# A change to a kernel

A Trainium2 kernel in raw Bass. Each change is traced through the code before it is run; then its result is given, and at the end why.

## The inputs

From the reference program:

~~~python
kernel_name = 'mk_gnn_resnorm_d4_gnn_r32_20a787'
~~~

The reference program's inputs, by name, type and shape:

~~~text
x: float32 [6250, 64]
src: int32 [100000]
dst: int32 [100000]
edge_attr_32: float32 [100000, 32]
edge_type_2: int32 [100000]
L0_gnn_relation_emb: float32 [2, 64]
L0_gnn_att_w: float32 [128, 1]
L0_gnn_att_b: float32 [1]
L0_gnn_W_w: float32 [64, 64]
L0_gnn_W_b: float32 [64]
L1_gnn_W_std: float32 [64, 64]
L1_gnn_a_src_std: float32 [64]
L1_gnn_a_dst_std: float32 [64]
L1_gnn_b_std: float32 [64]
L1_gnn_W_skip: float32 [128, 64]
L1_gnn_a_src_skip: float32 [64]
L1_gnn_a_dst_skip: float32 [64]
L1_gnn_b_skip: float32 [64]
L2_gnn_Wq: float32 [64, 64]
L2_gnn_bq: float32 [64]
L2_gnn_Wk: float32 [64, 64]
L2_gnn_bk: float32 [64]
L2_gnn_Wf: float32 [64, 64]
L2_gnn_bf: float32 [64]
L3_gnn_Wq: float32 [3, 64, 64]
L3_gnn_Wk: float32 [3, 64, 64]
L3_gnn_Wv: float32 [3, 64, 64]
L3_gnn_Wo: float32 [3, 64, 64]
L3_gnn_We: float32 [3, 32, 4]
L3_gnn_Wem: float32 [3, 160, 32]
L3_gnn_bem: float32 [3, 32]
L3_gnn_gn: float32 [3, 64]
L3_gnn_bn: float32 [3, 64]
L3_gnn_ge: float32 [3, 32]
L3_gnn_be: float32 [3, 32]
~~~

## The kernel

This version passes the check below. Parts that the changes do not touch are left out, as marked.

~~~python
from contextlib import ExitStack, contextmanager
import math
import numpy as np
import concourse.bass as bass
from concourse import mybir
F32 = mybir.dt.float32
I32 = mybir.dt.int32
BF16 = mybir.dt.bfloat16
F32R = mybir.dt.float32r
ALU = mybir.AluOpType
ACT = mybir.ActivationFunctionType
AX = mybir.AxisListType
P = 128
N, E, D, DE, NH = 6250, 100000, 64, 32, 4
C = -(-N // P)
NP = P * C
K = 28
# ... lines 18 to 22 left out
REP = 4
# ... lines 24 to 27 left out
class Link:
    def __init__(self, eng, sem, base=0):
        self.eng, self.sem, self.base, self.n = eng, sem, base, 0
# ... lines 31 to 36 left out
class Signals(dict):
    def __init__(self, nc, ctx, prefix, names, pairs):
        self.all = []
        for n in names.split():
            self[n] = ctx.enter_context(nc.semaphore(prefix + n))
            self.all.append(self[n])
        for n in pairs.split():
            self[n] = [ctx.enter_context(nc.semaphore(f"{prefix}{n}{i}")) for i in range(2)]
            self.all += self[n]
# ... lines 46 to 68 left out
class Phase:
    def __init__(self, nc, ctx):
        self.nc, self.ctx, self.opened, self.sems = nc, ctx, ExitStack(), []
# ... lines 72 to 80 left out
    def psum(self, name, shape):
        return self.ctx.enter_context(self.nc.psum_tensor(f"{name}_{self.nc.next_id()}", shape, F32))
# ... lines 83 to 105 left out
    return bass.IndirectOffsetOnAxis(ap=ap, axis=0)
def bc(ap, n):
    return ap.unsqueeze(len(ap.shape)).to_broadcast([*ap.shape, n])
def mid(ap, n):
    return ap.unsqueeze(1).to_broadcast([ap.shape[0], n, ap.shape[1]])
# ... lines 111 to 120 left out
    return (work, later), (halves, dict(pairs=[P, 2, K, P]))
def start(nc, g, a):
    with phase(nc) as ph:
# ... lines 124 to 128 left out
        banks = ph.psum("banks", [P, 8, 512])[:]
        g.key = ph.sbuf("key", [P, KT])
        g.ones = ph.sbuf("ones", [P, P])
        g.before, g.after = ph.sbuf("before", [P, P]), ph.sbuf("after", [P, P])
        ph.now = ph.block(drained=False)
        ready = prepare(nc, g, a, ph, banks, work, halves, later["b_rows"])
        layer0_edges(nc, g, a, ph, banks, later, ready)
def prepare(nc, g, a, ph, banks, tiles, halves, b_rows):
# ... lines 137 to 164 left out
    ps_hist, ps_cum, ps_tot, ps_w = (banks[:, i] for i in range(2, 6))
# ... lines 166 to 186 left out
    def _(act):
        act.wait_ge(s["zeros_set"], 1)
        act.dma_start(g.d_b64[0:EP, :].rearrange("(p k) w -> p (k w)", p=P).rearrange("p (r x) -> p r x", x=1568),
                      mid(zeros[:], KT * D // 1568)).then_inc(s["b_zeroed"], 16)
        for r in range(REP):
            act.dma_start(g.d_acc[r][0:2 * NP, :].rearrange("(p k) w -> p (k w)", p=P)
                          .rearrange("p (r x) -> p r x", x=1568),
                          mid(zeros[:], 2 * C * D // 1568)).then_inc(s["acc_zeroed"], 16)
# ... lines 195 to 209 left out
    def _(gp):
        gp.iota(iota_i[:], [[1, P]], base=0, channel_multiplier=0).then_inc(s["pool_link"], 1)
        gp.iota(pcol_i[:], [[0, 1]], base=0, channel_multiplier=1).then_inc(s["pool_link"], 1)
        gp.iota(ncol_i[:], [[P, C]], base=0, channel_multiplier=1).then_inc(s["pool_link"], 1)
        gp.iota(row_i[:], [[1, C]], base=0, channel_multiplier=C).then_inc(s["pool_link"], 1)
        gp.iota(kpos, [[1, KT]], base=0, channel_multiplier=KT).then_inc(s["pool_link"], 1)
# ... lines 216 to 221 left out
    def _(v):
        link = Link(v, s["dve_link"])
# ... lines 224 to 238 left out
        with v.Fori(0, LOOPS) as t:
            for b in range(2):
                cols = bass.ds((2 * t + b) * K, K)
# ... lines 242 to 256 left out
        nc.vector.tensor_copy(sums[:, 0], count[:]).then_inc(s["ready"], 1)
# ... lines 258 to 283 left out
        for part, ids in enumerate((hi_f, lo_f)):
# ... lines 285 to 312 left out
        nc.vector.tensor_scalar(bnd[:, 5:6], bnd[:, 4:5], -1.0, BIG, ALU.add, ALU.mult).then_inc(s["ready"], 1)
# ... lines 314 to 318 left out
    def _(pe):
# ... lines 320 to 332 left out
        pe.wait_ge(s["ready"], 1)
# ... lines 334 to 340 left out
        pe.wait_ge(s["ready"], 2)
# ... lines 342 to 347 left out
def layer0_edges(nc, g, a, ph, banks, tiles, ready):
# ... lines 349 to 351 left out
    SG_BANKS = len(SG)
# ... lines 353 to 356 left out
    b_rows, pairs, earlier, sums = (tiles[n] for n in "b_rows pairs earlier sums".split())
# ... lines 358 to 368 left out
    dot = ph.sbuf("dot", [P, C])
    prime = ph.sbuf("prime", [1, 2 * REP])
    ps_key, ps_sum, ps_same = (banks[:, 0], banks[:, 1]), banks[:, 2:2 + SG_BANKS], (banks[:, 6], banks[:, 7])
# ... lines 372 to 376 left out
    def _(sp):
# ... lines 378 to 380 left out
        with sp.Fori(0, LOOPS) as t:
            for b in range(2):
                cols = bass.ds((2 * t + b) * K, K)
                sp.wait_ge(s["b_turned"], 2 * t + b + 1)
                sp.dma_start(b_rows[:, 1 - b], edge_rows_after(g.d_b64, K)[:, cols, :]).then_inc(s["b_loaded"][1 - b], 16)
    @block.vector
    def _(v):
        nc.vector.memset(ps_same[0][:, 0:MASK_ROWS * K], 0.0)
        nc.vector.memset(mask_rows(ps_same[1])[:, :, 0:1], 0.0).then_inc(s["zeros_set"], 1)
# ... lines 390 to 405 left out
        with v.Fori(0, LOOPS) as t:
            for b in range(2):
                chunk = 2 * t + b
                link = Link(v, s["dve_link"], chunk * LINKS)
                cols = bass.ds(chunk * K, K)
                v.wait_ge(s["pairs_used"][b], t + 1)
                nc.vector.tensor_copy(key_f[:, b], g.key[:, cols]).then_inc(s["keys_f"], 1)
                v.wait_ge(s["keys_f"], chunk + 1)
                for i, (k0, k1) in enumerate(KG):
                    v.wait_ge(s["keys_turned"], len(KG) * chunk + i + 1)
                    pr = nc.vector.tensor_tensor(
                        pairs[:, b, k0:k1, :], ps_key[i % 2][:].rearrange("p (k e) -> p k e", e=P),
                        bc(key_f[:, b, k0:k1], P), ALU.is_equal)
# ... lines 419 to 421 left out
                link(nc.vector.scalar_tensor_tensor(first, g.seed[:, 0:D], g.same[:, bass.ds(chunk * K, 1)], first,
                                                    ALU.mult, ALU.add))
                for f0, f1 in SPREAD:
                    part = flat(b_f[:, b, f0:f1, :])
                    last = nc.vector.tensor_tensor_scan(part, ps_same[b][:, 0:MASK_ROWS * K], part, 0.0,
                                                        ALU.mult, ALU.add)
                last.then_inc(s["spread_done"][b], 1)
                v.wait_ge(s["spread_done"][b], t + 1)
# ... lines 430 to 432 left out
                for k0, k1 in KG:
                    last = nc.vector.tensor_tensor(earlier[:, k0:k1, :], pairs[:, b, k0:k1, :],
                                                   mid(g.after[:], k1 - k0), ALU.mult)
# ... lines 436 to 445 left out
    def _(pe):
        for b in range(2):
            pe.sem_inc(s["pairs_used"][b], 1)
        with pe.Fori(0, LOOPS) as t:
            for b in range(2):
# ... lines 451 to 461 left out
                pe.wait_ge(s["spread_done"][b], t + 1)
# ... lines 463 to 469 left out
    def _(act):
        act.sem_inc(s["sums_copied"], 1)
        act.sem_inc(s["b_turned"], 1)
        def turn_b(chunk, b, loads):
            nc.scalar.copy(mask_rows(ps_same[b])[:, :, 1:], mid(g.same[:, bass.ds(chunk * K + 1, K - 1)], MASK_ROWS))
# ... lines 475 to 479 left out
        act.wait_ge(ready["first_rows"], 16 * K)
# ... lines 481 to 493 left out
    def _(gp):
# ... lines 495 to 497 left out
        gp.wait_ge(ready["b_zeroed"], 16)
        gp.wait_ge(ready["firsts_ready"], 1)
        gp.wait_ge(ready["loaded"], 16 * 7)
# ... lines 501 to 503 left out
        gp.wait_ge(ready["acc_zeroed"], 16 * 2 * REP)
# ... lines 505 to 517 left out
                                          compute_op=ALU.add).then_inc(added[b][r], 16)
        for r in range(REP):
            for b in range(2):
                gp.wait_ge(added[b][r], 16 * (PER * LOOPS + 1))
        gp.wait_ge(s["x_spread"], 16 * C)
# ... lines 523 to 529 stand in the diff
KF_RING = 3
AHEAD = 2
# ... lines 532 to 539 stand in the diff
assert SETS * SET == C
def edge_tiles(kind, update=False, clear=None, **_):
    X = COLS.get(kind, 0)
    multi_kind = kind == "multi"
    H = NH if multi_kind else 1
    R = D + 2 * H
    TW = {"gat": D + 2, "dot": 2 * D, "multi": 2 * D + DE if update else 2 * D}[kind]
    BW = {"gat": 1, "dot": D, "multi": D + DE if update else D}[kind]
    EW = DE if kind == "multi" else 1
    tiles = dict(b_f=[P, 2, BW, K], values=[P, 2, R, K], state=[P, K, R], e_rows=[P, 2, K, EW],
                 e_T=[P, K // 4 if kind == "multi" else 1, P], sq=[P, K, EW],
                 zeros=[P, 96])
    tiles.update(mx=[D + H, P + 1], sm=[D + H, P + 1], fac=[D + H, 2, P])
    if kind == "multi":
        tiles.update(em_rows=[P, 1, K, EW], em_out=[P, K, EW])
# ... lines 555 to 565 stand in the diff
        self.keys = ph.sbuf("keys", [P, X, P])
        self.member = ph.sbuf("member", [P, X, SET])
        if self.wide:
            self.hot = ph.sbuf("hot", [P, 2, X // 2, SETS, P], F32R)
            self.pair = ph.sbuf("pair", [P, 2, SETS, KF, SET], F32R)
        else:
            self.hot = ph.sbuf("hot", [P, 2, X, SETS, P], F32R)
            self.pair = g.pair
def step_keys(g, X, step):
    return g.d_key[bass.ds(((step - 1) * PICKED + PICKED - X) * P, X * P)].partition_broadcast(P)
def load_first_keys(nc, g, sp, pk):
    sp.dma_start(pk.keys[:], step_keys(g, pk.X, pk.first + 1)).then_inc(pk.s["keys_loaded"], 16)
def one_hots(nc, g, act, pk, n, place, first=False):
# ... lines 579 to 581 left out
    for j in range(SETS):
        last = nc.scalar.activation(pk.hot[:, place, :, j, :], pk.keys[:], ACT.Abs,
                                    bias=g.row[:, j * SET:j * SET + 1], scale=-1.0)
    last.then_inc(pk.s["hot_link"], 1)
def one_hots_end(nc, act, pk, n, place):
    X = pk.X
    act.wait_ge(pk.s["hot_link"], n)
    for i0, i1 in ((0, X // 2), (X // 2, X)):
        part = pk.hot[:, place, i0:i1].rearrange("p x s e -> p (x s e)")
        last = nc.scalar.activation(part, part, ACT.Relu, bias=1.0, scale=-1.0)
    last.then_inc(pk.s["hot_made"], 1)
def half_hots(nc, g, act, pk, n, m, first=False):
    if not first:
        act.wait_ge(pk.s["cols_done"], pk.X * (n - 2) + 2 * (m + 1))
    act.wait_ge(pk.s["keys_loaded"], 16 * n)
    for j in range(SETS):
        last = nc.scalar.activation(pk.hot[:, m, :, j, :], pk.keys[:, 2 * m:2 * m + 2, :], ACT.Abs,
                                    bias=g.row[:, j * SET:j * SET + 1], scale=-1.0)
    last.then_inc(pk.s["hot_link"], 1)
    act.wait_ge(pk.s["hot_link"], 2 * (n - 1) + m + 1)
    part = pk.hot[:, m].rearrange("p x s e -> p (x s e)")
    nc.scalar.activation(part, part, ACT.Relu, bias=1.0, scale=-1.0).then_inc(pk.s["hot_made"], 1)
def split_set(nc, g, v, pk, j, heads, part):
    link = Link(v, pk.s["pair_link"], j)
    link(nc.vector.tensor_scalar(heads.bitcast(I32), part.bitcast(I32), HIGH, None, ALU.bitwise_and))
    nc.vector.tensor_copy(pk.pair[:, 0, j].rearrange("p w c -> p c w"), heads)
    nc.vector.tensor_tensor(pk.pair[:, 1, j].rearrange("p w c -> p c w"), part, heads,
                            ALU.subtract).then_inc(pk.s["pairs_made"], 1)
    v.wait_ge(pk.s["pairs_made"], j + 1)
# ... lines 611 to 617 stand in the diff
    table = {"gat": g.d_t66, "dot": g.d_t128, "multi": g.d_t160 if update else g.d_t128}[kind]
    TW = table.shape[1]
    v0 = TW - D if kind != "gat" else 0
    k0 = TW - 2 * D
    spread = {"gat": g.d_b1, "dot": g.d_b64, "multi": g.d_b96 if update else g.d_b64}[kind]
    BW = spread.shape[1]
    seed0 = D + 1 if kind == "gat" else 0
    states = g.d_e72 if kind == "multi" else g.d_e66
    multi = kind == "multi"
    EW = DE if multi else 1
    G4 = K // 4
    HALVES = ((0, 4), (4, G4))
    wide_rows = kind != "gat"
    MR = SPREAD_ROWS if wide_rows else 1
    PARTS = 1
    HEAD_ROWS = D // NH
    HF = D // H
    if multi:
# ... lines 636 to 645 stand in the diff
                   "b_loaded b_turned spread_done mask_ready q_first q_done carried em_first em_spread factors_wide states_done states_turned zeros_set "
                   "states_half tails_wide tails_turned join_link tails_shifted tails_exp tails_joined tails_given stored "
                   "first_link",
                   "idx_ready e_loaded gathered rows_used e_ready e_stored em_loaded em_stored", "edge_")
    rows = rows["rows"]
    b_f, values, state, e_rows, e_T, sq, zeros = (tiles[n] for n in "b_f values state e_rows e_T sq zeros".split())
    dot = kind == "dot"
    if dot:
        b_rows = g.h[:, 0:K, :]
        lent = views(flat(g.proj[:]), dict(prod=[P, K, D], found=[P, KF, SET]))
        prod, found = lent["prod"], lent["found"]
    else:
        b_rows, prod = tiles["b_rows"], tiles["prod"]
    idx = ph.sbuf("idx", [P, 2, K], I32)
    given = ph.sbuf("given", [P, FZ])
    carry = ph.sbuf("carry", [P, D]) if kind != "gat" else None
# ... lines 662 to 671 left out
    wide = ph.sbuf("tail_maxima", [P, FZ])
    mx, sm, fac = (tiles[n] for n in "mx sm fac".split())
    if X:
        picks, keys, hot, member = pk.s, pk.keys[:], pk.hot, pk.member
        if not dot:
            found = tiles["found"]
        HB = 2 if dot else 1
        AH, AT = pk.ahead, pk.first
# ... lines 680 to 688 stand in the diff
    weights = ps_w[:, 0:H * K].rearrange("p (h k) -> p h k", k=K)
    keep_z = ps_w[:, H * K:2 * H * K].rearrange("p (h k) -> p h k", k=K)
    keep = flat(ps_keep)[:, 0:(H * FR if multi else FR) * K].rearrange("p (f k) -> p f k", k=K)
    ps_t, ps_b = banks[:, 3, 0:2 * P], banks[:, 3, 2 * P:2 * P + 2 * FZ]
    THIRDS = [(i, q, min(q + 3, G4)) for i, q in enumerate(range(0, G4, 3))]
    def product(i, q0, q1):
        return ps_both[:, i, 0:(q1 - q0) * (16 + P)].rearrange("p (q x) -> p q x", x=16 + P)
    em_rows, em_out = (tiles[n] for n in ("em_rows", "em_out")) if multi else (None, None)
# ... lines 697 to 708 left out
    def _(sp):
        if multi:
            sp.dma_start(w_cat[:], a["w_cat"]).then_inc(s["loaded"], 16)
            if not update:
                sp.dma_start(g.d_em[EP:EP + K, :], g.d_edge[0:K, :]).then_inc(s["em_stored"][1], 16)
            if update:
                sp.dma_start(gs[:], a["e_norm"].partition_broadcast(P)).then_inc(s["loaded"], 16)
        for n in range(2, 2 if not X else 3 if dot else AH + 4):
            sp.wait_ge(picks["hot_made"], HB * (n - 1))
            sp.dma_start(keys, step_keys(g, X, n + AT)).then_inc(picks["keys_loaded"], 16)
        if clear is not None:
            sp.wait_ge(s["zeros_set"], 1)
        sp.wait_ge(ready["spread_done"], 16 * C)
        if update:
# ... lines 723 to 727 left out
        def one(t, b, more):
            chunk = 2 * t + b
            cols = bass.ds(chunk * K, K)
            if multi:
                if update:
                    sp.wait_ge(s["e_stored"][b], 16 * (t + 1))
                sp.sem_inc(s["sp_steps"], 1)
                sp.dma_start(e_rows[:, b], edge_rows(g.d_edge)[:, cols, :]).then_inc(s["e_loaded"][b], 16)
            sp.wait_ge(s["b_turned"], chunk + 2)
            sp.dma_start(b_rows[:], edge_rows_after(spread, 2 * K)[:, cols, :]).then_inc(s["b_loaded"], 16)
            if update:
                sp.sem_inc(s["sp_steps"], 1)
                sp.wait_ge(s["norm_filled"], chunk + 1)
                sp.dma_start(em_rows[:, 0], edge_rows_after(g.d_em, K)[:, cols, :]).then_inc(s["em_loaded"][0], 16)
            if X and more:
                sp.sem_inc(s["sp_steps"], 1)
                if dot:
                    sp.wait_ge(picks["hot_made"], 2 * (chunk + 2))
                    sp.dma_start(keys, step_keys(g, X, chunk + 3 + AT)).then_inc(picks["keys_loaded"], 16)
                else:
                    sp.wait_ge(picks["hot_made"], chunk + AH + 3)
                    sp.dma_start(keys, step_keys(g, X, chunk + AH + 4 + AT)).then_inc(picks["keys_loaded"], 16)
            if clear is not None:
                sp.dma_start(edge_rows(clear)[:, cols, :], mid(zeros[:], K)).then_inc(s["e_stored"][b], 16)
            if kind == "dot":
                sp.dma_start(edge_rows(g.d_edge)[:, cols, :],
                             edge_rows(a["edge_pad"])[:, cols, :]).then_inc(s["e_stored"][b], 16)
        pairs(sp, one)
        if multi and not update:
            sp.wait_ge(s["em_stored"][1], 16)
        if update:
            sp.wait_ge(s["em_loaded"][0], 16 * (CHUNKS + 1))
        if kind == "dot" or clear is not None:
# ... lines 761 to 763 left out
    def _(gp):
        def gather(t, b, columns):
# ... lines 766 to 768 left out
            for k in range(columns):
                gp.indirect_dma_start(rows[:, b, k, :], None, table[:, :],
# ... lines 771 to 777 left out
        gp.wait_ge(ready["spread_done"], 16 * C)
        gp.wait_ge(ready["seeded"], 16)
# ... lines 780 to 782 left out
    def _(act):
# ... lines 784 to 787 left out
        def widen_mask(start):
            nc.scalar.copy(same_w[:, :, 1:], mid(g.same[:, bass.ds(start + 1, K - 1)], MR)).then_inc(s["mask_ready"], 1)
# ... lines 790 to 795 left out
        def save_product(chunk, cols):
# ... lines 797 to 802 left out
            act.dma_start(edge_rows(g.d_em)[:, cols, :], em_out[:]).then_inc(s["em_stored"][0], 16)
# ... lines 804 to 807 left out
        for n in range(2, AH + 3 if X and not dot else 2):
            one_hots(nc, g, act, pk, n, n % 2, n == 2)
            one_hots_end(nc, act, pk, n, n % 2)
        for b in range(2):
            if update:
                act.dma_start(prime[0:1, 2 + b:3 + b], g.d_x[0:1, 0:1]).then_inc(s["e_stored"][b], 16)
# ... lines 814 to 820 stand in the diff
            half_hots(nc, g, act, pk, 2, 0)
# ... lines 822 to 830 stand in the diff
                act.wait_ge(s["pre_ready"], chunk + 1)
                nc.scalar.activation(norm, norm, ACT.Gelu_apprx_tanh).then_inc(s["gelu_done"], 1)
                act.wait_ge(s["centred"], chunk + 1)
                nc.scalar.activation(sq[:], norm, ACT.Square).then_inc(s["squared"], 1)
                act.wait_ge(s["var_ready"], chunk + 1)
# ... lines 836 to 838 left out
                act.dma_start(edge_rows(g.d_edge)[:, cols, :], e_rows[:, b]).then_inc(s["e_stored"][b], 16)
            if wide_rows:
                act.wait_ge(s["q_done"], chunk + 1)
                widen_mask((chunk + 1) * K)
            if multi:
                copy_logits(chunk)
            if X and not dot and more:
# ... lines 846 to 850 left out
            nc.scalar.activation(first_f[:], factors[:, 0, :, 0], ACT.Exp).then_inc(s["exps_done"], 1)
            for h in range(H):
                wide = nc.scalar.activation(keep[:, h * FR:(h + 1) * FR, 1:], mid(factors[:, 0, h, 1:], FR), ACT.Exp)
            wide.then_inc(s["factors_wide"], 1)
            if multi:
# ... lines 856 to 863 stand in the diff
                act.wait_ge(s["spread_done"], (PARTS + 1) * (chunk + 1) + 1)
            if update:
                act.wait_ge(s["em_first"], chunk + 2)
            turn_b(chunk + 2, b)
            act.wait_ge(s["stored"], 16 * (chunk + 1))
# ... lines 869 to 873 left out
            act.dma_start(edge_rows(states)[:, cols, :], state[:]).then_inc(s["stored"], 16)
            if dot and more:
                half_hots(nc, g, act, pk, chunk + 3, 0)
# ... lines 877 to 880 left out
        for b in range(2):
            if update:
                act.wait_ge(s["e_stored"][b], 16 * (LOOPS + 1))
        if multi:
            act.wait_ge(s["em_stored"][0], 16 * (CHUNKS + 1))
    @block.tensor
    def _(pe):
# ... lines 888 to 898 stand in the diff
                                              start=(j, part) == (0, 0), stop=(j, part) == (SETS - 1, 1))
                mm.then_inc(picks["cols_done"], 1)
        def wide_columns(n, first=False):
            for i in range(X):
                pe.wait_ge(picks["hot_made"], 2 * (n - 1) + i // 2 + 1)
                if not first or i >= 2:
                    pe.wait_ge(picks["cols_taken"], X * (n - 1) + i - 1)
                for h in range(2):
                    for j in range(SETS):
                        for part in range(2):
                            mm = nc.tensor.matmul(ps_cols[i][:, h], hot[:, i // 2, i % 2, j, :],
                                                  flat(pk.pair[:, part, j, h * HALF:(h + 1) * HALF, :]),
                                                  start=(j, part) == (0, 0), stop=(j, part) == (SETS - 1, 1))
                mm.then_inc(picks["cols_done"], 1)
        if dot:
            pe.wait_ge(picks["pairs_made"], SETS)
# ... lines 915 to 919 left out
            pe.wait_ge(picks["cols_taken"], X * CHUNKS)
        elif X:
            pe.wait_ge(picks["pairs_made"], SETS)
# ... lines 923 to 928 left out
        def join_tails():
# ... lines 930 to 932 left out
            nc.tensor.transpose(ps_t[0:FZ, 0:P], g.tail[:, 0:FZ], g.ident[:])
            nc.tensor.transpose(ps_t[0:FZ, P:2 * P], wide[:], g.ident[:]).then_inc(s["tails_turned"], 1)
            pe.wait_ge(s["tails_joined"], 1)
            nc.tensor.transpose(ps_b[:, 0:FZ], sm[:, 0:P], g.ident[0:FZ, 0:FZ])
            nc.tensor.transpose(ps_b[:, FZ:2 * FZ], mx[:, 0:P], g.ident[0:FZ, 0:FZ]).then_inc(s["tails_given"], 1)
# ... lines 938 to 940 left out
        pe.wait_ge(s["loaded"], 16 * (2 if update else 1))
# ... lines 942 to 949 left out
        def sums(chunk, b, round_):
# ... lines 951 to 961 left out
            for i, (q0, q1) in enumerate(HALVES):
                mm = nc.tensor.matmul(ps_em[:, i, 0:(q1 - q0) * P], g.ident[:], rows[:, b, 4 * q0:4 * q1, 0:DE],
                                      start=False, stop=True)
            mm.then_inc(s["pre_ready"], 1)
        with pe.Fori(0, LOOPS) as t:
            for b in range(2):
                chunk = 2 * t + b
                if update:
# ... lines 970 to 983 left out
    LINKS = {"gat": 6, "dot": 12, "multi": 17 if update else 11}[kind] + (1 + X if dot else 3 if X else 0)
    @block.vector
    def _(v):
        def wide_take(n, buf, i, link):
            if i == 0:
                link(nc.vector.tensor_tensor(member[:], mid(g.iota[:, 0:SET], X),
                                             bc(g.in_set[:, n + AT - 1, PICKED - X:], SET), ALU.is_equal))
            v.wait_ge(picks["cols_done"], X * (n - 1) + i + 1)
            nc.vector.tensor_tensor(found.rearrange("p (h w) c -> p h w c", h=2),
                                    ps_cols[i].rearrange("p h (w c) -> p h w c", c=SET),
                                    member[:, i].unsqueeze(1).unsqueeze(1).to_broadcast([P, 2, HALF, SET]),
                                    ALU.mult).then_inc(picks["cols_taken"], 1)
            v.wait_ge(picks["cols_taken"], X * (n - 1) + i + 1)
# ... lines 997 to 1003 stand in the diff
                nc.vector.tensor_tensor(found[:, i - i0], ps_cols[i].rearrange("p (w c) -> p w c", c=SET),
                                        mid(member[:, i], TW), ALU.mult).then_inc(picks["cols_taken"], 1)
            v.wait_ge(picks["cols_taken"], X * (n - 1) + i1)
            link(nc.vector.tensor_reduce(rows[:, buf, at + i0:at + i1, :], found[:, 0:i1 - i0], AX.X, ALU.add))
# ... lines 1008 to 1011 left out
        if dot:
            link = Link(v, s["first_link"])
            for i in range(X):
                wide_take(1, 0, i, link)
        if not X or dot:
            v.wait_ge(ready["spread_done"], 16 * C)
            v.wait_ge(ready["seeded"], 16)
        if clear is not None:
# ... lines 1020 to 1029 stand in the diff
        v.sem_inc(s["em_copied"], 1)
        v.wait_ge(s["state_init"], 1)
        if update:
            v.wait_ge(s["loaded"], 32)
        def spread_value(chunk, b, start, before):
            v.wait_ge(s["b_turned"], chunk + 1)
            first = b_f[:, b, :, 0]
# ... lines 1037 to 1045 stand in the diff
            first = b_f[:, b, 0:D, 0]
            nc.vector.scalar_tensor_tensor(first, carry[:], g.same[:, bass.ds(chunk * K, 1)], first,
                                           ALU.mult, ALU.add).then_inc(s["q_first"], 1)
            v.wait_ge(s["q_first"], chunk + 1)
            v.wait_ge(s["mask_ready"], chunk + 1)
        def spread_q(b, i):
            for f0 in range(0, HEAD_ROWS, MR):
                last = nc.vector.tensor_tensor_scan(ps_q[:, f0 * K:(f0 + MR) * K], ps_same[:, 0:MR * K],
# ... lines 1054 to 1061 left out
        def first_em(chunk, b, before):
            v.wait_ge(s["b_turned"], chunk + 1)
            first = b_f[:, b, D:, 0]
            nc.vector.scalar_tensor_tensor(first, before, g.same[:, bass.ds(chunk * K, 1)], first,
                                           ALU.mult, ALU.add).then_inc(s["em_first"], 1)
        def spread_em(chunk, b):
            v.wait_ge(s["em_first"], chunk + 1)
            v.wait_ge(s["mask_ready"], chunk + 1)
            for f0 in range(D, BW, MR):
                part = flat(b_f[:, b, f0:f0 + MR, :])
                last = nc.vector.tensor_tensor_scan(part, ps_same[:, 0:MR * K], part, 0.0, ALU.mult, ALU.add)
            last.then_inc(s["em_spread"], 1)
        if X and not dot:
            link = Link(v, s["first_link"])
            for n in range(1, AH + 1):
                at = KG - X * (AH + 1 - n)
                take(n, 0, at, 0, EARLY, link)
                take(n, 0, at, EARLY, X, link)
            take(AH + 1, 0, KG, 0, EARLY, link)
            v.wait_ge(ready["spread_done"], 16 * C)
            v.wait_ge(ready["seeded"], 16)
        if wide_rows:
# ... lines 1084 to 1086 left out
        if update:
            first_em(0, 0, g.seed[:, D:BW])
            spread_em(0, 0)
        if X and not dot:
            take(AH + 1, 0, KG, EARLY, X, link)
        def one(t, b, more):
            chunk = 2 * t + b
            link = Link(v, s["dve_link"], chunk * LINKS)
            G, B, V = rows[:, b], b_f[:, b].rearrange("p f k -> p k f"), values[:, b]
            cut_c = g.cut[:, bass.ds(chunk * K, K)]
            if wide_rows:
                first_q(chunk, b)
                link(spread_q(b, 0))
                if update:
                    v.wait_ge(s["em_spread"], chunk + 1)
                    first_em(chunk + 1, 1 - b, b_f[:, b, D:, K - 1])
            else:
                v.wait_ge(s["spread_done"], 2 * (chunk + 1))
            v.wait_ge(s["gathered"][b], 16 * (KG * (t + 1) - (X * AH if X and b == 0 else 0)))
            nc.vector.tensor_copy(idx[:, b], g.src[:, bass.ds((chunk + 2) * K, K)]).then_inc(s["idx_ready"][b], 1)
            if update:
# ... lines 1108 to 1114 left out
                nc.vector.scalar_tensor_tensor(norm, bc(stat[:, 0], DE), -1.0 / DE, norm,
# ... lines 1116 to 1121 left out
                link(nc.vector.tensor_tensor(norm, norm, mid(gs[:, 0], K), ALU.mult))
                v.wait_ge(s["rooted"], chunk + 1)
                link(nc.vector.reciprocal(stat[:, 1], stat[:, 1]))
                link(nc.vector.tensor_tensor(norm, norm, bc(stat[:, 1], DE), ALU.mult))
                nc.vector.tensor_tensor(e, norm, mid(gs[:, 1], K), ALU.add).then_inc(s["e_ready"][b], 1)
            if kind == "gat":
# ... lines 1128 to 1130 left out
            else:
                for i in range(0 if not update else 2, NH):
# ... lines 1133 to 1146 left out
                if kind == "dot":
                    link(nc.vector.scalar_tensor_tensor(logits[:, 0], logits[:, 0], 0.2, logits[:, 0],
                                                        ALU.mult, ALU.max))
                if dot and (more or b == 0):
# ... lines 1151 to 1161 left out
            link(nc.vector.tensor_tensor(factors[:, 0], maxima[:, :, 0:K], mid(cut_c, H), ALU.add))
# ... lines 1163 to 1207 left out
        widen_maxima(nc, wide, values[:, 1, FZ:R, K - 1], D, H).then_inc(s["tails_wide"], 1)
        link = Link(v, s["join_link"])
# ... lines 1210 to 1221 left out
PART_BUFS = 2
TURNS = ((0, 4), (4, GC))
assert C == NG * GC and GC <= 8
def node_tiles(kind, width=D, extra=False, w_o=None, out_w=0, out=None, lent=False, **_):
    R = D + 2 * (NH if kind == "multi" else 1)
    summing = kind == "sum"
    tiles = dict(agg=[P, C, D], part=[P, PART_BUFS if summing else 1, 2, REP, GC * D if summing else 1],
                 st=[P, C, 1 if summing else R], own=[P, 1 if summing else GC, D], tmp=[P, GC, D + 2])
    if lent:
        tiles.update(tmp=[P, GC, KF], out=[P, C, out_w - KF], kf=[P, KF_RING, GC, KF])
# ... lines 1232 to 1237 left out
def nodes(nc, g, ph, banks, turned, tiles, kind, rows=None, bias=None, gelu=False, renew=False, w_o=None, h_norm=None, copy=None,
# ... lines 1239 to 1241 left out
    H = NH if kind == "multi" else 1
    FZ = D + H
    R = FZ + H
    states = g.d_e72 if kind == "multi" else g.d_e66
    gat, multi, summing = kind == "gat", kind == "multi", kind == "sum"
# ... lines 1247 to 1250 left out
    PARTS, BUFS = 2 * REP, PART_BUFS
# ... lines 1252 to 1271 left out
    part, st, own, heads = (tiles[n] for n in "part st own tmp".split())
# ... lines 1273 to 1277 left out
    both = ph.sbuf("both", [P, FZ])
# ... lines 1279 to 1345 left out
    def _(v):
        link = Link(v, s["dve_link"])
        def join():
# ... lines 1349 to 1358 left out
            nc.vector.tensor_copy(merged[:, FZ:R], both[:, D:FZ]).then_inc(s["scanned"], 1)
# ... lines 1360 to 1365 left out
        def finish(j):
            cols = slice(*groups[j])
            v.wait_ge(s[f"collected{j}"], 16 * (PARTS if summing else GC))
# ... lines 1369 to 1404 left out
            nc.vector.tensor_tensor(fresh[:, cols, :], own[:], mid(bias_sb[:], GC), ALU.add).then_inc(s["summed"], 1)
        def normalise(j, n=0):
            cols = slice(*groups[j])
# ... lines 1408 to 1437 left out
        def split(j):
            v.wait_ge(s["result_copied"], NB * (j + 1))
            part = kf[:, j % KF_RING] if lent else g.proj[:, slice(*groups[j]), :]
# ... lines 1441 to 1459 left out
    def _(act):
# ... lines 1461 to 1463 left out
        def first_hots():
            if pk.wide:
                for m in range(2):
                    half_hots(nc, g, act, pk, 1, m, True)
# ... lines 1468 to 1472 left out
        def functions(j):
            cols = slice(*groups[j])
            if gat:
                act.wait_ge(s["shifted"], j + 1)
                nc.scalar.activation(flat(share[:]), flat(share[:]), ACT.Exp).then_inc(s["exp_done"], 1)
            if gelu:
                act.wait_ge(s["summed"], j + 1)
                nc.scalar.activation(fresh[:, cols, :], fresh[:, cols, :], ACT.Gelu).then_inc(s["gelu_done"], 1)
# ... lines 1481 to 1523 left out
    def _(pe):
# ... lines 1525 to 1528 left out
        for p, (step, j) in enumerate(order):
            src, src_T, w = turned_rows(step, j)
            ready = "summed" if step == "mix" else "normed" if norm else "gelu_done"
            pe.wait_ge(s[ready], j + 1)
# ... lines 1533 to 1559 left out
    def _(gp):
# ... lines 1561 to 1572 left out
        if out_w:
            d, f0, f1 = spread
            for j, (c0, c1) in enumerate(groups):
                gp.wait_ge(s["result_copied"], NB * (j + 1))
                for c in range(c0, c1):
                    gp.indirect_dma_start(d[:, :], offset(g.idx_first[:, c:c + 1]),
                                          out[:, c, f0 - at_out:f1 - at_out], None).then_inc(s["spread_done"], 16)
            tables_stored(gp)
            gp.indirect_dma_start(g.seed[:, 0:seed[1]], None, seed[0][:, :],
                                  offset(g.dst0[:])).then_inc(s["seeded"], 16)
    return dict(s, copied=NB * NG)
def layer(nc, g, node, edge=None):
    with phase(nc) as ph:
        turned, rows = ph.shared("turned", *[f for f, _ in (node_tiles(**node), edge_tiles(**edge) if edge else ({}, {}))])
# ... lines 1587 to 1593 stand in the diff
class Graph:
    pass
def build(nc, a, out):
    g = Graph()
    with ExitStack() as ctx:
        def sb(name, shape, dt=F32):
            return ctx.enter_context(nc.sbuf_tensor(name, shape, dt))
# ... lines 1601 to 1604 left out
        g.ident, g.iota = sb("ident", [P, P]), sb("iota", [P, P])
        g.pcol = sb("pcol", [P, 1])
        g.row = sb("row", [P, C])
        g.same, g.cut = sb("same", [P, KT + 2 * K]), sb("cut", [P, KT])
        g.src = sb("src", [P, KT + 2 * K], I32)
        g.in_set = sb("in_set", [P, STEPS, PICKED])
# ... lines 1611 to 1625 left out
        g.d_key = dram("d_key", [(STEPS + 1) * PICKED * P])
        start(nc, g, a)
        def w_edges(i):
            return {k: a[k][i] for k in ("w_cat", "e_norm")}
        with scratch(nc, "proj", [P, C, D + 2]) as proj:
          g.proj = proj
          with scratch(nc, "pair", [P, 2, SETS, D + 2, SET], F32R) as pair:
            g.pair = pair
# ... lines 1634 to 1640 stand in the diff
                              **dict(gat, weights=g.gat_w[:, 0, :])), dict(kind="gat", clear=g.d_b96, ahead=2))
          layer(nc, g, dict(kind="gat", rows=g.x, bias=a["b_skip"], renew=True, lent=True, weights=a["l2_w"], extra=True,
                            out_w=3 * D, tables=[(g.d_t128, 0, 2 * D), (g.d_q64, 2 * D, 3 * D)],
                            spread=(g.d_b64, 2 * D, 3 * D), seed=(g.d_q64, D)), dict(kind="dot", a=a, ahead=0))
        layer(nc, g, dict(kind="dot", rows=g.x, copy=g.h, weights=a["l3_w0"], extra=True, out_w=192,
                          tables=[(g.d_t128, 0, 128), (g.d_q64, 128, 192)], spread=(g.d_b64, 128, 192),
                          seed=(g.d_q64, D)), dict(kind="multi", a=w_edges(0)))
        with nc.Fori(0, 2) as i:
            layer(nc, g, dict(kind="multi", rows=g.h, w_o=a["w_o"][i], h_norm=a["h_norm"][i], weights=a["l3_w"][i + 1],
                              extra=True, out_w=256, tables=[(g.d_t160, 0, 160), (g.d_q96, 160, 256)],
                              spread=(g.d_b96, 160, 256), seed=(g.d_q96, 96)),
                  dict(kind="multi", a=w_edges(i + 1), update=True))
        layer(nc, g, dict(kind="multi", w_o=a["w_o"][2], h_norm=a["h_norm"][2], store=out))
_OUT = ((N, D), "float32")
def lay_out(x, src, dst, edge_attr_32, edge_type_2, L0_gnn_relation_emb, L0_gnn_att_w, L0_gnn_att_b, L0_gnn_W_w,
# ... lines 1656 to 1687 left out
    return {
# ... lines 1689 to 1695 left out
        "l0_w": np.concatenate([L0_gnn_W_w.T, L0_gnn_W_b[None]]),
# ... lines 1697 to 1701 left out
        "w_o": L3_gnn_Wo, "h_norm": np.stack([L3_gnn_gn, L3_gnn_bn], 1),
# ... lines 1703 to 1715 left out
~~~

## The check

Each version is built for the chip and then run in the instruction-level simulator with its race detector on. The run must end, and the outputs must be finite and agree with the reference within bounds. A version can fail by a data race, a semaphore race, a deadlock, NaN or inf, wrong values, a read of memory that it has not written, or a refusal by the build. The simulator fills memory that was never written with NaN and refuses most reads of bytes that still belong to an earlier tile. The race detector takes semaphore waits and drains, with what follows from them, as order. Queue order serves between TensorE's matmuls and transposes, except in the row-tile case below; on another engine it does not order a compute instruction's write after an earlier compute instruction's read, whatever the distance. It also counts as data races, when nothing orders them, two engines on one PSUM bank and 32-partition quadrant, reads included; two matmuls from different row tiles of one tiling mode into one bank and quadrant; and two Pool instructions in which different Q7 cores both read or both write the same 16 partitions, the cores being counted from each operand's start partition. A wait on an engine's compute instruction covers its earlier compute instructions. Most reads of SBUF or PSUM bytes last written under another tensor's name are refused, padding included.

## Change 1, to the kernel above

~~~diff
--- before.py
+++ after.py
@@ -523,7 +523,8 @@
 NG = 7
 GC = C // NG
 GROUPS = [(j * GC, (j + 1) * GC) for j in range(NG)]
-COLS = {"gat": 7, "dot": 4}
+COLS = {"gat": 8, "dot": 4}
+FIRST_COLS = 7
 PICKED = max(COLS.values())
 HALF = D
 KF = 2 * D
@@ -532,8 +533,7 @@
 STEPS = AHEAD + CHUNKS
 SETS = 7
 SET = C // SETS
-RING = 5
-EARLY = 3
+RING = 6
 HIGH = -4096
 KEYS = (STEPS + 1) * PICKED
 KEY_TURNS = [(r, min(r + P, KEYS)) for r in range(0, KEYS, P)]
@@ -555,11 +555,11 @@
     if kind != "dot":
         tiles.update(b_rows=[P, K, BW], prod=[P, K, D if multi_kind else 1])
     if kind == "gat":
-        tiles.update(found=[P, max(EARLY, X - EARLY), TW, SET])
+        tiles.update(found=[P, X // 2, TW, SET])
     return dict(rows=[P, 2, K, TW]), tiles
 class Picks:
-    def __init__(self, nc, g, ph, kind, ahead):
-        X = self.X = COLS[kind]
+    def __init__(self, nc, g, ph, kind, ahead, cols=None):
+        X = self.X = cols or COLS[kind]
         self.ahead, self.first = ahead, AHEAD - ahead
         self.wide = kind == "dot"
         self.s = ph.signals("hot_link hot_made keys_loaded cols_done cols_taken pair_link pairs_made", prefix="pick_")
@@ -611,7 +611,7 @@
 def widen_maxima(nc, out, maxima, width, heads):
     nc.vector.tensor_copy(out[:, 0:width].rearrange("p (h d) -> p h d", h=heads), bc(maxima, width // heads))
     return nc.vector.tensor_copy(out[:, width:width + heads], maxima)
-def edges(nc, g, ph, banks, rows, tiles, ready, kind, pk=None, a=None, update=False, clear=None, ahead=0):
+def edges(nc, g, ph, banks, rows, tiles, ready, kind, pk=None, a=None, update=False, clear=None, ahead=0, cols=None):
     H = NH if kind == "multi" else 1
     FZ = D + H
     R = FZ + H
@@ -636,10 +636,11 @@
         FR = HF // 2
         SCANS = [(h * HF + f, h * HF + f + FR, h * FR) for h in range(H) for f in range(0, HF, FR)]
     else:
-        FR = FZ // 2 + 1
-        SCANS = [(0, FR, 0), (FR, FZ, 0)]
+        FR = FZ // 2 + 1 if wide_rows else FZ // 4 + 1
+        SCANS = [(f, min(f + FR, FZ), 0) for f in range(0, FZ, FR)]
     FA = SCANS[len(SCANS) // 2 - 1][1]
-    X = COLS.get(kind, 0)
+    X = pk.X if pk else 0
+    EARLY = X // 2
     KG = K - X
     s = ph.signals("pool_steps sp_steps we_read state_init dve_link logits_done exps_done loaded e_turned e_copied "
                    "we_product we_ready em_copied norm_filled pre_ready gelu_done centred squared var_ready rooted tail_saved "
@@ -680,9 +681,12 @@
         if dot:
             ps_cols = [banks[:, 2 * (i % 2):2 * (i % 2) + 2, 0:SET * HALF] for i in range(X)]
         else:
-            ps_cols = [banks[:, i % RING, 0:SET * TW] for i in range(X)]
+            bank_of = [i if i < RING else i - RING // 2 - 1 for i in range(X)]
+            ps_cols = [banks[:, i, 0:SET * TW] for i in bank_of]
     ps_eT, ps_em, ps_both, ps_same, ps_w, ps_keep = (
         banks[:, 0], banks[:, 1:3], banks[:, 1:4], banks[:, 5, 256:], banks[:, 5], banks[:, 6:8])
+    if kind == "gat":
+        ps_w, ps_keep = banks[:, 7], banks[:, 6:7]
     ps_q = banks[:, 4, 0:HEAD_ROWS * K]
     q_rows = ps_q.rearrange("p (f k) -> p f k", k=K)
     same_w = ps_same[:, 0:MR * K].rearrange("p (f k) -> p f k", k=K)
@@ -814,7 +818,8 @@
         if multi:
             act.dma_start(prime[0:1, 4:5], g.d_x[0:1, 0:1]).then_inc(s["em_stored"][0], 16)
         act.wait_ge(s["state_init"], 1)
-        widen_mask(0)
+        if wide_rows:
+            widen_mask(0)
         for b in range(2):
             turn_b(b, b)
         if dot:
@@ -822,9 +827,8 @@
         def one(t, b, more):
             chunk = 2 * t + b
             cols = bass.ds(chunk * K, K)
-            if not wide_rows:
-                act.wait_ge(s["spread_done"], (PARTS + 1) * (chunk + 1))
-                widen_mask((chunk + 1) * K)
+            if dot and (more or b == 0):
+                half_hots(nc, g, act, pk, chunk + 2, 1)
             if multi and not update:
                 turn_e(chunk)
             if update:
@@ -856,8 +860,6 @@
                 save_product(chunk, cols)
             if X and not dot and more:
                 one_hots_end(nc, act, pk, chunk + AH + 3, (b + AH + 1) % 2)
-            if dot and (more or b == 0):
-                half_hots(nc, g, act, pk, chunk + 2, 1)
             if wide_rows:
                 act.wait_ge(s["q_done"], chunk + 1)
             else:
@@ -888,11 +890,11 @@
         def columns(n, place, first=False):
             pe.wait_ge(picks["hot_made"], n)
             for i in range(X):
-                if i >= RING:
-                    pe.wait_ge(picks["cols_taken"], X * (n - 1) + i - RING + 1)
+                users = [x for x in range(X) if bank_of[x] == bank_of[i]]
+                if i > users[0]:
+                    pe.wait_ge(picks["cols_taken"], X * (n - 1) + users[0] + 1)
                 elif not first:
-                    last_user = max(x for x in range(X) if x % RING == i)
-                    pe.wait_ge(picks["cols_taken"], X * (n - 2) + last_user + 1)
+                    pe.wait_ge(picks["cols_taken"], X * (n - 2) + users[-1] + 1)
                 for j in range(SETS):
                     for part in range(2):
                         mm = nc.tensor.matmul(ps_cols[i], hot[:, place, i, j, :], flat(g.pair[:, part, j]),
@@ -997,7 +999,7 @@
             link(nc.vector.tensor_reduce(rows[:, buf, KG + i, :], found, AX.X, ALU.add))
         def take(n, buf, at, i0, i1, link):
             if i0 == 0:
-                link(nc.vector.tensor_tensor(member[:], mid(g.iota[:, 0:SET], X), bc(g.in_set[:, n + AT - 1, :], SET),
+                link(nc.vector.tensor_tensor(member[:], mid(g.iota[:, 0:SET], X), bc(g.in_set[:, n + AT - 1, PICKED - X:], SET),
                                              ALU.is_equal))
             for i in range(i0, i1):
                 v.wait_ge(picks["cols_done"], X * (n - 1) + i + 1)
@@ -1020,10 +1022,11 @@
             nc.vector.memset(zeros[:], 0.0).then_inc(s["zeros_set"], 1)
         nc.vector.memset(maxima[:], -BIG)
         nc.vector.memset(values[:, 1], 0.0)
-        nc.vector.memset(keep[:, :, 0:1], 0.0)
+        if wide_rows:
+            nc.vector.memset(same_w[:, :, 0:1], 0.0)
         if multi:
             nc.vector.memset(keep_z[:, :, 0:1], 0.0)
-        nc.vector.memset(same_w[:, :, 0:1], 0.0).then_inc(s["state_init"], 1)
+        nc.vector.memset(keep[:, :, 0:1], 0.0).then_inc(s["state_init"], 1)
         for b in range(2):
             v.sem_inc(s["states_turned"], 1)
         v.sem_inc(s["we_read"], 1)
@@ -1037,9 +1040,9 @@
             nc.vector.scalar_tensor_tensor(first, before, g.same[:, bass.ds(start, 1)], first,
                                            ALU.mult, ALU.add).then_inc(s["spread_done"], 1)
             v.wait_ge(s["spread_done"], 2 * chunk + 1)
-            v.wait_ge(s["mask_ready"], chunk + 1)
             part = flat(b_f[:, b])
-            nc.vector.tensor_tensor_scan(part, ps_same[:, 0:K], part, 0.0, ALU.mult, ALU.add).then_inc(s["spread_done"], 1)
+            nc.vector.tensor_tensor_scan(part, g.same[:, bass.ds(start, K)], part, 0.0,
+                                         ALU.mult, ALU.add).then_inc(s["spread_done"], 1)
         def first_q(chunk, b):
             v.wait_ge(s["b_turned"], chunk + 1)
             v.wait_ge(s["carried"], chunk + 1)
@@ -1587,7 +1590,7 @@
         wide, chunk = ph.shared("wide", *[f for _, f in (node_tiles(**node), edge_tiles(**edge) if edge else ({}, {}))])
         banks = ph.psum("banks", [P, 8, 512])[:]
         ph.now = ph.block()
-        pk = Picks(nc, g, ph, edge["kind"], edge["ahead"]) if edge and edge["kind"] in COLS else None
+        pk = Picks(nc, g, ph, edge["kind"], edge["ahead"], edge.get("cols")) if edge and edge["kind"] in COLS else None
         ready = nodes(nc, g, ph, banks, turned, wide, pk=pk, **node)
         if edge:
             edges(nc, g, ph, banks, rows, chunk, ready, pk=pk, **edge)
@@ -1634,7 +1637,7 @@
             gat = dict(out=proj, out_w=D + 2, from_sbuf=True, tables=[(g.d_t66, 0, D + 2)],
                        spread=(g.d_b1, D + 1, D + 2), seed=(g.d_t66, D + 2))
             std = dict(gat, weights=g.gat_w[0:D, 1, :])
-            layer(nc, g, dict(kind="sum", rows=g.x, w_o=a["l0_w"], **std), dict(kind="gat", ahead=0))
+            layer(nc, g, dict(kind="sum", rows=g.x, w_o=a["l0_w"], **std), dict(kind="gat", ahead=0, cols=FIRST_COLS))
             with nc.Fori(0, 3):
                 layer(nc, g, dict(kind="gat", rows=g.h, bias=a["b_std"], gelu=True, **std), dict(kind="gat", ahead=2))
             layer(nc, g, dict(kind="gat", rows=g.xh, bias=a["b_std"], gelu=True, width=2 * D,
~~~

### Trace

1. Hunks in order.
- Constants: `COLS["gat"]` 7 to 8, so `PICKED` = 8; `FIRST_COLS = 7`; `RING` 6; global `EARLY` removed. `KEYS`, `g.in_set`, `g.d_key` grow with `PICKED`.
- `found` becomes `[P, X // 2, TW, SET]`, X from `COLS`, so 4 slots.
- `Picks` takes `cols`; `edges` takes `cols`.
- `FR`, `SCANS`, `FA` for gat; `X = pk.X`; local `EARLY = X // 2`.
- `bank_of` places columns in banks 0 to 5; gat `ps_w` moves to bank 7, `ps_keep` to bank 6.
- `widen_mask` dropped for gat, with its `spread_done` wait; dot `half_hots(..., 1)` moves to the head of `one`.
- `columns` waits rewritten through `users`.
- `take` slices `in_set[..., PICKED - X:]`.
- Memsets reordered; `state_init` rides on the `keep` memset.
- `spread_value` scans with `g.same` from SBUF; `mask_ready` wait removed.
- First gat layer gets `cols=7`.

2. Shapes. C = 49, SET = 7, TW = 66, so `SET * TW` = 462 fp32, inside one bank. First layer: X = 7, EARLY = 3, halves 3 and 4 columns; later gat layers: X = 8, EARLY = 4, halves 4 and 4. `found` has 4 slots in both, indices `i - i0` at most 3. With AH = 2, X = 8: KG = 20, `at` = 20 − 16 = 4 for n = 1 and 12 for n = 2, then KG; rows 4 to 27 are picked and 0 to 3 gathered, matching `KG * (t + 1) - X * AH` = 4 at t = 0, b = 0. `member` is `[P, X, SET]` and the new slice has X entries. For X = 7 `step_keys` starts at column `PICKED - X` = 1, the same offset as the `in_set` slice. `edge_tiles(**edge)` absorbs `cols` through `**_`.

3. Scans. gat: FZ = 65, FR = 17, SCANS = (0,17), (17,34), (34,51), (51,65); FA = SCANS[1][1] = 34. `keep` spans 17 × 28 = 476 columns of `flat(banks[:, 6:7])`, which has 512. dot: FR = 33, range(0, 65, 33) gives (0,33), (33,65), the former list, FA = 33. The loop that consumes `SCANS` and `FA` is left out; the multi kind already feeds it eight entries. `LINKS` for gat stays 6 + 3, and whether link calls depend on the scan count cannot be read.

4. Bank map. X = 8: `i - RING // 2 - 1` = i − 4, so bank_of = [0,1,2,3,4,5,2,3]. X = 7: [0,1,2,3,4,5,2]. The DVE increments `cols_taken` once per column in order, so column x of step n is free at X(n−1) + x + 1. X = 8, n = 1 (first): columns 0 to 5 no wait; column 6 waits for 3, column 7 for 4. n = 2: column 0 waits 1, column 1 waits 2, column 2 waits users[-1] + 1 = 7, column 3 waits 8, column 4 waits 5, column 5 waits 6, column 6 waits 8 + 3 = 11, column 7 waits 12. Middle n = 10: column 2 waits 64 + 7 = 71, which is column 6 of step 9. Each wait names the last reader of that bank. X = 7, n = 2: column 2 waits 7, column 6 waits 7 + 3 = 10, column 3 waits 4. All bank reuses between PE and DVE are covered, and each group opens with `start=(j, part) == (0, 0)`.

5. Can the new waits cycle? Column 6 needs column 2 taken, column 7 needs column 3. Both lie in the early half (i < EARLY = 4; for X = 7 column 2 < 3). The early take of step n needs columns 0 to 3 of n, which need at most column 7 of n − 1, taken in the late half of n − 1 before it. The order early(n), late(n), early(n + 1) holds in the printed prologue; the in-loop takes are left out. No cycle in the printed lines.

6. Banks 5, 6, 7 in gat. Bank 5 held `ps_same` and `ps_w`; it now takes column 5 from PE. The gat writers of `ps_same` in bank 5 were `widen_mask` and the `same_w` memset, both now under `wide_rows`, and its reader the one in `spread_value`, now `g.same`. `weights` is built from `ps_w` after the reassignment, so it lands in bank 7; `keep` in bank 6. Before, `keep` spanned banks 6 and 7 and `weights` shared bank 5 with the mask; now they are separate banks. Does bank 5 collide with the node phase of the same layer? Its bank use is left out. For the first step, `columns` runs after `pe.wait_ge(picks["pairs_made"], SETS)`, whose increments come from `split_set` on the DVE in `split(j)` after `result_copied` reaches `NB * (j + 1)`; at j = 6 all node results have left PSUM. `ps_t`/`ps_b` in bank 3 were already shared with the column ring.

7. Removed ACT block: the wait `spread_done >= 2 * (chunk + 1)` at the head of `one`. A later line keeps `act.wait_ge(s["spread_done"], (PARTS + 1) * (chunk + 1) + 1)` before `turn_b(chunk + 2, b)`: value 3 at chunk 0, which covers the scan of chunk 0 on `b_f[:, 0]` and the first op of chunk 1 that reads it. The overwrite of `b_f[:, b]` stays ordered. The removed `mask_ready` wait on the DVE only guarded the mask; `b_turned` still guards `b_f`.

8. New scan operand. Old mask: column 0 zero, columns 1.. from `g.same[start + 1 ...]`. New: column 0 is `g.same[start]`, multiplied by the initial 0.0; `g.same` is finite, since the `scalar_tensor_tensor` above already multiplies by that element, so the product is 0. Both inputs are SBUF tiles starting at partition 0, so the quadrant rule in the Trainium skill, "VectorE: DVE Perf Modes", is met. `g.same` has `KT + 2 * K` columns; the highest read, start + K − 1 with start up to KT, equals what `widen_mask((chunk + 1) * K)` read before (start + 1 to start + K − 1). The writer is the start phase, under the name `same`.

9. `state_init`. It now rides on the `keep` memset, the last of the group; a wait on it covers the earlier `same_w` and `keep_z` memsets. ACT's `wait_ge(s["state_init"], 1)` precedes its writes to `keep[..., 1:]` and `widen_mask(0)`.

10. Moved `half_hots(chunk + 2, 1)`, dot, X = 4, n = chunk + 2. It waits `cols_done >= 4 * chunk + 4`, PE done with step chunk + 1, and `keys_loaded >= 16 * (chunk + 2)`. `hot_link` order: (2,0), (2,1), (3,0), (3,1), unchanged, waits 2(n − 1) + m + 1 = 4 at chunk 0. Keys for step chunk + 3 are loaded after `hot_made >= 2 * (chunk + 2)`, which this call raises. Chunk 0: step 1 is fully taken in the DVE prologue, whose waits need the node-phase hots and pairs (`pairs_made`), so `cols_done` = 4 arrives. Chunk c: step c + 1 columns 2, 3 need `hot_made` 2c + 2, raised at the head of chunk c − 1, and `cols_taken` of columns 0, 1 of step c + 1, which the DVE takes in chunk c − 1 under `if dot and (more or b == 0)`; that body is left out. Those takes need `half_hots(c + 1, 0)` at the end of ACT chunk c − 2, already past. Keys for step c + 2 were issued by SP in trip c − 1 after `b_turned >= c + 1`, raised in ACT chunk c − 2, and were already needed by `half_hots(c + 2, 0)` at the end of chunk c − 1. `hot[:, 1]` is overwritten only after PE's reads, by the `cols_done` wait.

11. Space. Per partition at X = 8: `hot` 2 × 8 × 7 × 128 × 4 = 57,344 B against 50,176, plus 512 B in `keys`, 28 B in `member`, and `in_set` growth of STEPS × 4 B. About 7.6 KiB more in the later gat layers; the first layer stays at 7 columns. The total cannot be formed, since the shared tiles and many allocations are left out. The key layout in `prepare` over `KEYS` and `KEY_TURNS` is also left out.

12. Weighing. No printed line gives a fault on any schedule. The open points, in order of meeting: SBUF room at build (step 11), key preparation for 8 columns, the hidden scan loop. The riskiest new access is PE's write of columns 6 and 7 into banks 2 and 3 while the DVE reads neighbouring columns, closed by `pe.wait_ge(picks["cols_taken"], X * (n - 1) + users[0] + 1)` and its `users[-1]` partner. The forecast is a pass.

Verdict before the run: it passes the check (chance of passing: 66 in 100).

### Result

The version passed the check. It also gave the right result on a Trainium2 chip.

## Why change 1 passed

A near version failed with a data race:

~~~text
PsumBankConflict: PSUM bank conflict (core 0): DVE READ(banks_1567) and the earlier Activation WRITE(banks_1567) both use PSUM bank 7, partitions 0-31, and nothing orders them: the earlier instruction is Activation instruction #269 and engine DVE is only synchronized with Activation instructions through #268.
Prior Instruction I-2854 : ACT Activation out=[dt.float32@banks_1567_set+3073:[[4096, 128], [28, 33], [1, 27]]] in=[dt.float32@factors_2438_set+1:[[56, 128], [0, 33], [1, 27]], 0, 1, 0] func=ActivationFunctionType.Exp  update:S[edge_factors_wide]++1
[cut]
~~~

From that version to this one (the hunks that bear on the fault; 3 others are left out):

~~~diff
--- before.py
+++ after.py
@@ -637,6 +637,6 @@
         SCANS = [(h * HF + f, h * HF + f + FR, h * FR) for h in range(H) for f in range(0, HF, FR)]
     else:
-        FR = FZ // 2 + 1
-        SCANS = [(0, FR, 0), (FR, FZ, 0)]
+        FR = FZ // 2 + 1 if wide_rows else FZ // 4 + 1
+        SCANS = [(f, min(f + FR, FZ), 0) for f in range(0, FZ, FR)]
     FA = SCANS[len(SCANS) // 2 - 1][1]
     X = pk.X if pk else 0
@@ -687,5 +687,5 @@
         banks[:, 0], banks[:, 1:3], banks[:, 1:4], banks[:, 5, 256:], banks[:, 5], banks[:, 6:8])
     if kind == "gat":
-        ps_w, ps_same = banks[:, 7, 512 - 3 * K:512 - K], banks[:, 7, 512 - K:]
+        ps_w, ps_keep = banks[:, 7], banks[:, 6:7]
     ps_q = banks[:, 4, 0:HEAD_ROWS * K]
     q_rows = ps_q.rearrange("p (f k) -> p f k", k=K)
@@ -1042,7 +1041,7 @@
                                            ALU.mult, ALU.add).then_inc(s["spread_done"], 1)
             v.wait_ge(s["spread_done"], 2 * chunk + 1)
-            v.wait_ge(s["mask_ready"], chunk + 1)
             part = flat(b_f[:, b])
-            nc.vector.tensor_tensor_scan(part, ps_same[:, 0:K], part, 0.0, ALU.mult, ALU.add).then_inc(s["spread_done"], 1)
+            nc.vector.tensor_tensor_scan(part, g.same[:, bass.ds(start, K)], part, 0.0,
+                                         ALU.mult, ALU.add).then_inc(s["spread_done"], 1)
         def first_q(chunk, b):
             v.wait_ge(s["b_turned"], chunk + 1)
~~~

The weak point was where to put gat's small PSUM tiles once `RING = 6` gives bank 5 to the picked columns. The near version moved them into bank 7: `ps_w, ps_same = banks[:, 7, 512 - 3 * K:512 - K], banks[:, 7, 512 - K:]`, while `FR = FZ // 2 + 1` = 33 left `keep` at 33 × 28 = 924 columns from the start of bank 6, 412 of them in bank 7. The message names that write: an Exp with pattern `[28, 33]` at offset 3073 = 6 × 512 + 1, incrementing `factors_wide`. The DVE read is cut from the message; it is likely a read of `weights`. The columns are disjoint (0 to 411 against 428 and up), but the rule is per bank and quadrant: the Trainium skill, "PSUM — Partial Sum Buffer", states that two engines on one bank and quadrant collide even at different addresses, and the message applies it.

This version closes it with `FZ // 4 + 1` = 17, so `keep` is 476 columns inside `banks[:, 6:7]`, `ps_w` has bank 7 alone, and the scan takes its mask from `g.same` in SBUF.

The trace in hindsight. Steps 3 and 6 decided it: `keep` at 476 of 512 columns in bank 6, `weights` alone in bank 7, no gat access to the mask in bank 5. Step 6 gave the separation as a fact, without naming the ACT write against DVE read that it removes; step 12 ranked the column ring as the riskiest access instead. Steps 3, 5, 6, 10 and 11 rested on left-out lines: the scan loop, the in-loop takes, the node phase's banks, the SBUF total. The pass settles SBUF room, key preparation for 8 columns and the `LINKS` count with four scans.

To carry over. When a change takes another PSUM bank and repacks the remaining tiles, compute each tile's column span to see which banks it reaches, and check that every pair of engines sharing a bank and quadrant is ordered by a semaphore, disjoint columns included.
